# A change to a kernel

A Trainium2 kernel in Tile for eight cores. Each change is traced through the code before it is run; then its result is given, and at the end why.

## The inputs

From the reference program:

~~~python
kernel_name = 'mk_adaln_d2_jaxref_r8_5f5e69'
~~~

The reference program's inputs, by name, type and shape, before any split over the cores:

~~~text
L0_attn_X: bfloat16 [32, 256, 128]
L0_attn_W_q: bfloat16 [128, 128]
L0_attn_W_k: bfloat16 [128, 128]
L0_attn_W_v: bfloat16 [128, 128]
L0_attn_b_q: bfloat16 [128]
L0_attn_b_k: bfloat16 [128]
L0_attn_b_v: bfloat16 [128]
L0_ffn_w_gate: bfloat16 [352, 128]
L0_ffn_w_up: bfloat16 [352, 128]
L0_ffn_w_down: bfloat16 [128, 352]
L0_c: bfloat16 [32, 128]
L0_wmod: bfloat16 [128, 768]
L1_attn_qkv_kernel: bfloat16 [128, 384]
L1_attn_qkv_bias: bfloat16 [1, 384]
L1_ffn_gate_w: bfloat16 [8, 128]
L1_ffn_w1: bfloat16 [8, 128, 704]
L1_ffn_w2: bfloat16 [8, 704, 128]
L1_ffn_w3: bfloat16 [8, 128, 704]
L1_c: bfloat16 [32, 128]
L1_wmod: bfloat16 [128, 768]
~~~

## The kernel

This version passes the check below. Lines that stand in the diff are not repeated here, as marked.

~~~python
import concourse.bass as bass
import concourse.tile as tile
from concourse import mybir
F32 = mybir.dt.float32
F16 = mybir.dt.float16
BF = mybir.dt.bfloat16
I32 = mybir.dt.int32
ALU = mybir.AluOpType
AF = mybir.ActivationFunctionType
AX = mybir.AxisListType
GRID_K = float(0.19 ** 0.5 * 2 ** 11)
GRID_C = float(1.05 * 2 ** 22)
ALL8 = ("core_a", "core_b", "hbm")
def input_shard_spec():
    return {
        "L0_attn_X": (ALL8, None, None),
        "L0_c": (ALL8, None),
        "L1_c": (ALL8, None),
    }
def bc(ap, dim, n):
    shp = list(ap.shape)
    a = ap.unsqueeze(dim)
    shp.insert(dim, n)
    return a.to_broadcast(shp)
def kernel(tc, ins, outs):
    nc = tc.nc
    V, A, G, PE, SP = nc.vector, nc.scalar, nc.gpsimd, nc.tensor, nc.sync
    import contextlib
    es = contextlib.ExitStack()
    with es:
        es.enter_context(nc.allow_low_precision(reason="16-bit operands"))
        es.enter_context(nc.allow_non_contiguous_dma(reason="small strided loads"))
        cst = es.enter_context(tc.tile_pool(name="cst", bufs=1))
# ... lines 34 to 51 stand in the diff
        bq_b = stp.tile([128, 2], BF, name="bq_b")
        for i, k in enumerate(("q", "k")):
            SP.dma_start(out=bq_b[:, i:i + 1], in_=ins["L0_attn_b_" + k][:].rearrange("(d o) -> d o", o=1))
        bv_b = cst.tile([1, 128], BF, name="bv_b")
        SP.dma_start(out=bv_b[:], in_=ins["L0_attn_b_v"][:].rearrange("(o d) -> o d", o=1))
        wgu_b = stp.tile([88, 8, 128], BF, name="wgu_b")
        SP.dma_start(out=wgu_b[:, 0:4, :], in_=ins["L0_ffn_w_gate"][:, :].rearrange("(c p) d -> p c d", p=88))
        SP.dma_start(out=wgu_b[:, 4:8, :], in_=ins["L0_ffn_w_up"][:, :].rearrange("(c p) d -> p c d", p=88))
        wd_b = stp.tile([128, 352], BF, name="wd_b")
        SP.dma_start(out=wd_b[:], in_=ins["L0_ffn_w_down"][:, :])
        SP.dma_start(out=wm_b[:, 1, :], in_=ins["L1_wmod"][:, :])
        wqkv_b = stp.tile([128, 384], BF, name="wqkv_b")
        SP.dma_start(out=wqkv_b[:], in_=ins["L1_attn_qkv_kernel"][:, :])
        b1_b = stp.tile([128, 3], BF, name="b1_b")
        for i in range(3):
            SP.dma_start(out=b1_b[:, i:i + 1], in_=ins["L1_attn_qkv_bias"][:, :].rearrange("o (j t e) -> t j e o", j=16, t=3)[i].flatten_outer_dims() if False else
                         ins["L1_attn_qkv_bias"][:, :].rearrange("o (j t e) -> t j (e o)", j=16, t=3)[i], allow_slow_non_contiguous=True)
        gwT = cst.tile([128, 4], BF, name="gwT")
        SP.dma_start(out=gwT[:], in_=ins["L1_ffn_gate_w"][0:4, :].rearrange("e d -> d e"), allow_slow_non_contiguous=True)
        w1 = cst.tile([128, 4, 704], BF, name="w1")
        w3 = cst.tile([128, 4, 704], BF, name="w3")
        w2 = cst.tile([128, 22, 128], BF, name="w2")
        for e in range(4):
            SP.dma_start(out=w1[:, e, :], in_=ins["L1_ffn_w1"][e])
            SP.dma_start(out=w3[:, e, :], in_=ins["L1_ffn_w3"][e])
        for e in range(4):
            ep, o = divmod(e, 2)
            base = ep * 11 + o * 5
            SP.dma_start(out=w2[:, base:base + 5, :], in_=ins["L1_ffn_w2"][e, 0:640, :].rearrange("(c p) d -> p c d", p=128))
            SP.dma_start(out=w2[64 * o:64 * o + 64, ep * 11 + 10, :], in_=ins["L1_ffn_w2"][e, 640:704, :])
        idf = cst.tile([128, 128], F32, name="idf")
        G.memset(idf[:], 1.0)
        G.affine_select(out=idf[:], in_=idf[:], compare_op=ALU.is_equal, fill=0.0, base=0, pattern=[[-1, 128]], channel_multiplier=1)
        idh = cst.tile([128, 128], F16, name="idh")
        V.tensor_copy(out=idh[:], in_=idf[:])
        idb = cst.tile([128, 128], BF, name="idb")
        V.tensor_copy(out=idb[:], in_=idf[:])
        mkf = stp.tile([128, 64], F32, name="mkf")
        G.iota(mkf[:], pattern=[[1, 16], [16, 4]], base=0, channel_multiplier=0, allow_small_or_imprecise_dtypes=True)
        tpf = stp.tile([128, 1], F32, name="tpf")
        pti = stp.tile([128, 3], I32, name="pti")
        G.iota(pti[:, 0:1], pattern=[[0, 1]], base=0, channel_multiplier=1)
        V.tensor_scalar(out=pti[:, 1:2], in0=pti[:, 0:1], scalar1=3, scalar2=4, op0=ALU.bitwise_and, op1=ALU.logical_shift_left)
        V.tensor_scalar(out=pti[:, 2:3], in0=pti[:, 0:1], scalar1=2, scalar2=15, op0=ALU.logical_shift_right, op1=ALU.bitwise_and)
# ... lines 96 to 142 stand in the diff
        V.tensor_scalar(out=bqf[:, 0:1], in0=bqf[:, 0:1], scalar1=qsc, scalar2=None, op0=ALU.mult)
        w1q = cst.tile([128, 3, 16, 8], BF, name="w1q")
        G.tensor_copy(out=w1q[:], in_=wqkv_b[:].rearrange("p (j t e) -> p t j e", j=16, t=3))
        b1f = cst.tile([128, 3], F32, name="b1f")
# ... lines 147 to 161 stand in the diff
            V.reciprocal(out=iv, in_=sc)
# ... lines 163 to 193 stand in the diff
        X2 = X3 = X1
        OUT = cst.tile([128, 8, 128], BF, name="OUT")
        def ln_stats(src, T):
            st = sm.tile([128, T, 6], F32, tag="st", name="st")
            for t in range(T):
                V.bn_stats(out=st[:, t, :], in_=src[:, t, :])
            mv = sm.tile([128, 6, T], F32, tag="mv", name="mv")
            V.tensor_tensor(out=mv[:, 0, :], in0=st[:, :, 1], in1=st[:, :, 4], op=ALU.subtract)
            V.tensor_tensor(out=mv[:, 1, :], in0=st[:, :, 1], in1=st[:, :, 4], op=ALU.add)
            V.tensor_tensor(out=mv[:, 2, :], in0=st[:, :, 2], in1=st[:, :, 5], op=ALU.add)
            V.tensor_tensor(out=mv[:, 0, :], in0=mv[:, 0, :], in1=mv[:, 0, :], op=ALU.mult)
            V.scalar_tensor_tensor(out=mv[:, 2, :], in0=mv[:, 0, :], scalar=32.0, in1=mv[:, 2, :], op0=ALU.mult, op1=ALU.add)
            V.tensor_scalar(out=mv[:, 2, :], in0=mv[:, 2, :], scalar1=1.0 / 128, scalar2=1e-5, op0=ALU.mult, op1=ALU.add)
# ... lines 207 to 313 stand in the diff
            for t in range(4):
                A.activation(out=xn[:, t, :], in_=src[:, t, :], func=AF.Identity, scale=rstd[:, t:t + 1], bias=nmr[:, t:t + 1])
            pt = bank(P, "ptl", (128, 512), F16)
            for t in range(4):
                PE.transpose(pt[:, t * 128:(t + 1) * 128], xn[:, t, :], idh[:])
            for b in range(2):
                bb = 2 * P + b
                V.tensor_scalar(out=dst[:, b * 256:(b + 1) * 256], in0=pt[:, b * 256:(b + 1) * 256],
                                scalar1=FM[1][:, sl, bb:bb + 1], scalar2=FM[1][:, sh, bb:bb + 1], op0=ALU.mult, op1=ALU.add)
        def l1_attn(P):
            t0 = 4 * P
            hT = wk.tile([128, 512], F16, tag="hTh", name="hTa")
            ln_to_T(X2[:, t0:t0 + 4, :], P, 0, 1, hT)
            qd = wk.tile([128, 3, 512], F16, tag="qd", bufs=1, name="qd")
            for i in range(3):
                pq = bank(P, "pq1")
                PE.matmul(pq[:], lhsT=w1q[:, i, :, :], rhs=hT[:], start=True, stop=True)
                A.activation(out=qd[:, i, :], in_=pq[:], func=AF.Identity, scale=1.0 / 16 if i == 0 else 1.0, bias=b1f[:, i:i + 1])
            dq = dr.tile([3, 128, 512], F16, tag="dq", name="dq")
            SP.dma_start(out=dq[:].rearrange("i p t -> p i t"), in_=qd[:])
            qt = QKVT[P]
            for g in range(4):
# ... lines 336 to 342 stand in the diff
            for q8 in range(4):
                pvt = bank(P, "pvt", (128, 8, 128), F16)
                for u in range(8):
                    hk = q8 * 8 + u
# ... lines 347 to 353 stand in the diff
            for hu in range(2):
                p1s, p2s = [], []
# ... lines 356 to 362 stand in the diff
                    for hl in range(4):
                        hh = hu * 4 + hl
                        s1 = bank(P, "s1")
                        for k in range(4):
                            n = (4 - k) * 64
                            for ab in range(2):
                                g = gp * 2 + ab
                                lw = kr[32 * g:32 * g + 8, 0, hh * 4 + k, :, :].rearrange("e j r -> e (j r)")
                                rv = qt[32 * g:32 * g + 8, 0, :, hh * 16 + 4 * k:hh * 16 + 16].rearrange("e j (c r) -> e c j r", r=4)
                                if k == 2:
                                    o = s2[64 * ab:64 * ab + 64, hl, :]
                                else:
                                    o = s1[64 * ab:64 * ab + 64, offs[k]:offs[k] + n]
                                PE.matmul(o, lhsT=lw, rhs=rv, start=True, stop=True)
                        A.activation(out=p1[:, hl, :], in_=s1[:], func=AF.Exp)
                    A.activation(out=p2[:], in_=s2[:], func=AF.Exp)
                    p1v = p1[:, :, 0:128].rearrange("p h (a s) -> p h a s", a=2)
# ... lines 380 to 386 stand in the diff
                        hl = h2 * 2 + hq
                        hh = hu * 4 + hl
                        for k in range(4):
                            n = (4 - k) * 64
                            for g in range(4):
                                gp, ab = divmod(g, 2)
                                if k == 2:
                                    rv = p2s[gp][64 * ab:64 * ab + 64, hl, :]
                                else:
                                    rv = p1s[gp][64 * ab:64 * ab + 64, hl, offs[k]:offs[k] + n]
                                c0 = ((hh * 4 + k) * 4 + g) * 16
                                PE.matmul(av[32 * g:32 * g + 32, hq, 256 - n:256], lhsT=vp[64 * ab:64 * ab + 64, c0:c0 + 32], rhs=rv, start=(k == 0), stop=(k == 3))
# ... lines 399 to 414 stand in the diff
                V.scalar_tensor_tensor(out=on[:, c], in0=oT[:, 0, c], scalar=FM[1][:, 2, 2 * P + b:2 * P + b + 1], in1=rs[:, c], op0=ALU.mult, op1=ALU.mult)
            pt = bank(P, "ptx")
            for t in range(4):
                PE.transpose(pt[:, t * 128:(t + 1) * 128], on[:, t * 128:(t + 1) * 128], idf[:])
            V.tensor_tensor(out=X3[:, t0:t0 + 4, :], in0=pt[:].rearrange("p (t d) -> p t d", t=4), in1=X2[:, t0:t0 + 4, :], op=ALU.add)
        def l1_moe(P):
            t0 = 4 * P
            hT = wk.tile([128, 512], F16, tag="hTh", name="hTm")
            ln_to_T(X3[:, t0:t0 + 4, :], P, 3, 4, hT)
            pl = bank(P, "pl")
            for t in range(4):
                PE.matmul(pl[:, t * 4:t * 4 + 4], lhsT=hT[:, t * 128:(t + 1) * 128], rhs=gwT[:], start=True, stop=True)
            lg = sm.tile([128, 4, 4], F32, tag="lg", name="lg")
            V.tensor_copy(out=lg[:], in_=pl[:, 0:16].rearrange("p (t e) -> p t e", e=4))
            rk = sm.tile([128, 4, 4], F32, tag="rk", name="rk")
            cm = sm.tile([128, 4, 3], F32, tag="cm", name="cm")
            V.memset(rk[:, :, 0:1], 3.0)
            V.memset(rk[:, :, 1:2], 2.0)
            V.memset(rk[:, :, 2:3], 1.0)
            V.memset(rk[:, :, 3:4], 0.0)
            for d in (1, 2, 3):
                n = 4 - d
                V.tensor_tensor(out=cm[:, :, 0:n], in0=lg[:, :, 0:n], in1=lg[:, :, d:4], op=ALU.is_ge)
                V.tensor_tensor(out=rk[:, :, 0:n], in0=rk[:, :, 0:n], in1=cm[:, :, 0:n], op=ALU.subtract)
                V.tensor_tensor(out=rk[:, :, d:4], in0=rk[:, :, d:4], in1=cm[:, :, 0:n], op=ALU.add)
            mx = sm.tile([128, 4], F32, tag="mx", name="mx")
            ex = sm.tile([128, 4, 4], F32, tag="ex", name="ex")
            V.tensor_scalar(out=rk[:], in0=rk[:], scalar1=1.5, scalar2=0.5, op0=ALU.is_lt, op1=ALU.mult)
            V.tensor_tensor(out=ex[:], in0=rk[:], in1=lg[:], op=ALU.mult)
            V.tensor_reduce(out=mx[:], in_=ex[:], axis=AX.X, op=ALU.add)
# ... lines 445 to 451 stand in the diff
            ht = wk.tile([128, 512], F16, tag="ht", name="ht")
            A.activation(out=ht[:], in_=pth[:], func=AF.Copy)
            xe = wk.tile([128, 4, 4, 128], F16, tag="xe", bufs=1, name="xe")
            for t in range(4):
                dg = wk.tile([128, 4, 128], F16, tag="dg", name="dg")
                for e in range(4):
                    G.tensor_scalar(out=dg[:, e, :], in0=idh[:], scalar1=ex[:, t, e:e + 1], scalar2=0.0, op0=ALU.mult, op1=ALU.add)
# ... lines 459 to 470 stand in the diff
                    e = 2 * ep + cc // 5
                    hc = (cc % 5) * 128
                    PE.matmul(pg[:], lhsT=w1[:, e, hc:hc + 128], rhs=hT[:], start=True, stop=True)
                    PE.matmul(pu[:], lhsT=w3[:, e, hc:hc + 128], rhs=xe[:, e, :, :], start=True, stop=True)
                else:
                    PE.matmul(pg[:], lhsT=wl[:, 0, ep, :], rhs=hT[:], start=True, stop=True)
                    for o in range(2):
                        PE.matmul(pu[64 * o:64 * o + 64, :], lhsT=wl[:, 1, ep, 64 * o:64 * o + 64], rhs=xe[:, 2 * ep + o, :, :], start=True, stop=True)
                sl = wk.tile([128, 512], F16, tag="sl", name="sl", bufs=2)
                A.activation(out=sl[:], in_=pg[:], func=AF.Silu)
# ... lines 481 to 488 stand in the diff
            for t in range(4):
                PE.transpose(pt[:, t * 128:(t + 1) * 128], ys[:, t * 128:(t + 1) * 128], idf[:])
            V.tensor_tensor(out=OUT[:, t0:t0 + 4, :], in0=pt[:].rearrange("p (t d) -> p t d", t=4), in1=X3[:, t0:t0 + 4, :], op=ALU.add)
        def exchange(P):
            with tc.collective(replica_groups=[list(range(8))], shared_outs=[every[P][:]], sems=1) as cc:
                (recv,) = cc.sems
                cc.remote_dma_broadcast_einops(every[P][:].rearrange("p r t d -> p r (t d)"), OUT[:, 4 * P:4 * P + 4, :].rearrange("p t d -> p (t d)"), remote_sem=recv, repeat="R p f -> S p R f")
                cc.wait_inc(recv, 16, acquire=[every[P][:]])
# ... lines 497 to 512 stand in the diff
        for P in range(2):
            q = late.tile([128, 3, 16, 128], F16, name=f"qkvt{P}")
            G.memset(q[:, 1:3, :, :], 0.0)
            QKVT.append(q)
            v = late.tile([128, 32 * 64 + 16], BF, name=f"vp{P}")
# ... lines 518 to 526 stand in the diff
~~~

## The check

Each version is built for the chip and then run in the instruction-level simulator with its race detector on. The run must end, and the outputs must be finite and agree with the reference within bounds. A version can fail by a data race, a semaphore race, a deadlock, NaN or inf, wrong values, a read of memory that it has not written, or a refusal by the build. The simulator fills memory that was never written with NaN and refuses most reads of bytes that still belong to an earlier tile. Tile gives a tile its slot at its first write; tiles of one tag take their slots in the order in which the code first writes them, while other ready work may be reordered; a deadlock over slots is found when the kernel is built.

## Change 1, to the kernel above

~~~diff
--- before.py
+++ after.py
@@ -34,18 +34,20 @@
         wk = es.enter_context(tc.tile_pool(name="wk", bufs=2))
         sm = es.enter_context(tc.tile_pool(name="sm", bufs=4))
         dr = es.enter_context(tc.tile_pool(name="dr", bufs=2, space=bass.MemoryType.DRAM))
-        ps = es.enter_context(tc.tile_pool(name="ps", bufs=4, space=bass.MemoryType.PSUM))
+        ps = es.enter_context(tc.tile_pool(name="ps", bufs=8, space=bass.MemoryType.PSUM))
         stc = contextlib.ExitStack()
         stp = stc.enter_context(tc.tile_pool(name="stp", bufs=1))
         def bank(P, name, shape=(128, 512), dt=F32):
-            return ps.tile(list(shape), dt, tag=f"g{P}", name=name)
+            return ps.tile(list(shape), dt, tag="g", name=name)
         xb = cst.tile([128, 8, 128], BF, name="xb")
-        SP.dma_start(out=xb[:], in_=ins["L0_attn_X"][:, :, :].flatten_outer_dims().rearrange("(t p) d -> p t d", p=128))
+        xv = ins["L0_attn_X"][:, :, :].flatten_outer_dims().rearrange("(t p) d -> p t d", p=128)
         cT = stp.tile([128, 2, 4], BF, name="cT")
+        wm_b = stp.tile([128, 2, 768], BF, name="wm_b")
         SP.dma_start(out=cT[:, 0, :], in_=ins["L0_c"][:, :].rearrange("b d -> d b"), allow_slow_non_contiguous=True)
+        A.dma_start(out=xb[:, 0:2, :], in_=xv[:, 0:2, :])
+        SP.dma_start(out=wm_b[:, 0, :], in_=ins["L0_wmod"][:, :])
         SP.dma_start(out=cT[:, 1, :], in_=ins["L1_c"][:, :].rearrange("b d -> d b"), allow_slow_non_contiguous=True)
-        wm_b = stp.tile([128, 2, 768], BF, name="wm_b")
-        SP.dma_start(out=wm_b[:, 0, :], in_=ins["L0_wmod"][:, :])
+        SP.dma_start(out=xb[:, 2:8, :], in_=xv[:, 2:8, :])
         wq_b = stp.tile([128, 3, 128], BF, name="wq_b")
         for i, k in enumerate(("q", "k", "v")):
             SP.dma_start(out=wq_b[:, i, :], in_=ins["L0_attn_W_" + k][:, :])
@@ -96,47 +98,58 @@
         V.tensor_tensor(out=tpf[:], in0=pti[:, 1:2], in1=pti[:, 2:3], op=ALU.add)
         mk = cst.tile([128, 64], BF, name="mk")
         V.tensor_scalar(out=mk[:], in0=mkf[:], scalar1=tpf[:, 0:1], scalar2=None, op0=ALU.is_ge)
-        oh = stp.tile([4, 4, 128], F32, name="oh")
-        G.memset(oh[:], 1.0)
-        G.affine_select(out=oh[:], in_=oh[:], compare_op=ALU.is_equal, fill=0.0, base=0, pattern=[[-1, 4], [0, 128]], channel_multiplier=1)
+        ohf = stp.tile([12, 3, 4, 128], F32, name="ohf")
+        G.memset(ohf[:], 1.0)
+        G.affine_select(out=ohf[:], in_=ohf[:], compare_op=ALU.is_equal, fill=0.0, base=0, pattern=[[-4, 3], [-1, 4], [0, 128]], channel_multiplier=1)
+        oh = stp.tile([12, 4, 128], BF, name="oh")
+        G.tensor_tensor(out=oh[:], in0=ohf[:, 0], in1=ohf[:, 1], op=ALU.add)
+        G.tensor_tensor(out=oh[:], in0=oh[:], in1=ohf[:, 2], op=ALU.add)
         ones1 = cst.tile([1, 128], BF, name="ones1")
         G.memset(ones1[:], 1.0)
-        sT = stp.tile([128, 2, 4], F32, name="sT")
-        A.activation(out=sT[:], in_=cT[:], func=AF.Tanh, scale=0.5)
-        V.scalar_tensor_tensor(out=sT[:], in0=sT[:], scalar=1.0, in1=cT[:], op0=ALU.add, op1=ALU.mult)
-        V.tensor_scalar(out=sT[:], in0=sT[:], scalar1=0.5, scalar2=None, op0=ALU.mult)
-        wm = stp.tile([128, 2, 768], F32, name="wm")
-        A.activation(out=wm[:, 0, :], in_=wm_b[:, 0, :], func=AF.Copy)
-        G.tensor_copy(out=wm[:, 1, :], in_=wm_b[:, 1, :])
-        FM = []
-        for l in range(2):
+        def split3(src, dst, shape):
+            r = stp.tile(shape, F32, name="r3")
+            V.tensor_copy(out=dst(0), in_=src)
+            V.tensor_tensor(out=r[:], in0=src, in1=dst(0), op=ALU.subtract)
+            V.tensor_copy(out=dst(1), in_=r[:])
+            V.tensor_tensor(out=r[:], in0=r[:], in1=dst(1), op=ALU.subtract)
+            V.tensor_copy(out=dst(2), in_=r[:])
+        FM = [cst.tile([128, 6, 4], F32, name=f"fm{l}") for l in range(2)]
+        def modulation(l):
+            sT = stp.tile([128, 4], F32, name="sT")
+            A.activation(out=sT[:], in_=cT[:, l, :], func=AF.Tanh, scale=0.5)
+            V.scalar_tensor_tensor(out=sT[:], in0=sT[:], scalar=1.0, in1=cT[:, l, :], op0=ALU.add, op1=ALU.mult)
+            V.tensor_scalar(out=sT[:], in0=sT[:], scalar1=0.5, scalar2=None, op0=ALU.mult)
+            s3 = stp.tile([128, 3, 4], BF, name="s3")
+            split3(sT[:], lambda i: s3[:, i, :], [128, 4])
             pf = bank(1, "pf")
             for c in range(6):
-                PE.matmul(pf[:, c * 4:(c + 1) * 4], lhsT=wm[:, l, c * 128:(c + 1) * 128], rhs=sT[:, l, :], start=True, stop=True)
-            fm = cst.tile([128, 6, 4], F32, name=f"fm{l}")
-            V.tensor_copy(out=fm[:], in_=pf[:, 0:24].rearrange("p (c b) -> p c b", b=4))
-            V.tensor_scalar(out=fm[:, 1, :], in0=fm[:, 1, :], scalar1=1.0, scalar2=None, op0=ALU.add)
-            V.tensor_scalar(out=fm[:, 4, :], in0=fm[:, 4, :], scalar1=1.0, scalar2=None, op0=ALU.add)
-            for c in (2, 5):
-                sg = sm.tile([128, 4], F32, tag="sg", name="sg")
-                V.tensor_scalar(out=sg[:], in0=fm[:, c, :], scalar1=0.0, scalar2=2.0, op0=ALU.is_ge, op1=ALU.mult)
-                ab = sm.tile([128, 4], F32, tag="ab", name="ab")
-                V.scalar_tensor_tensor(out=ab[:], in0=fm[:, c, :], scalar=-1.0, in1=fm[:, c, :], op0=ALU.mult, op1=ALU.max)
-                V.tensor_scalar(out=ab[:], in0=ab[:], scalar1=0.25, scalar2=None, op0=ALU.max)
-                V.scalar_tensor_tensor(out=fm[:, c, :], in0=sg[:], scalar=-1.0, in1=ab[:], op0=ALU.add, op1=ALU.mult)
-            FM.append(fm)
-        rowp = bank(1, "rowp")
-        rows = stp.tile([4, 4, 128], F32, name="rows")
-        for i, c in enumerate((2, 3, 4, 5)):
-            PE.transpose(rowp[0:4, i * 128:(i + 1) * 128], FM[0][:, c, :], idf[:])
-        V.tensor_copy(out=rows[:], in_=rowp[0:4, :].rearrange("p (c d) -> p c d", c=4))
+                PE.matmul(pf[:, c * 12:(c + 1) * 12], lhsT=wm_b[:, l, c * 128:(c + 1) * 128], rhs=s3[:], start=True, stop=True)
+            fm = FM[l]
+            V.tensor_reduce(out=fm[:], in_=pf[:, 0:72].rearrange("p (c i b) -> p c b i", i=3, b=4), axis=AX.X, op=ALU.add)
+            f2 = fm[:, 1:5:3, :]
+            V.tensor_scalar(out=f2, in0=f2, scalar1=1.0, scalar2=None, op0=ALU.add)
+            f2 = fm[:, 2:6:3, :]
+            sg = stp.tile([128, 2, 4], F32, name="sg")
+            V.tensor_scalar(out=sg[:], in0=f2, scalar1=0.0, scalar2=2.0, op0=ALU.is_ge, op1=ALU.mult)
+            ab = stp.tile([128, 2, 4], F32, name="ab")
+            V.scalar_tensor_tensor(out=ab[:], in0=f2, scalar=-1.0, in1=f2, op0=ALU.mult, op1=ALU.max)
+            V.tensor_scalar(out=ab[:], in0=ab[:], scalar1=0.25, scalar2=None, op0=ALU.max)
+            V.scalar_tensor_tensor(out=f2, in0=sg[:], scalar=-1.0, in1=ab[:], op0=ALU.add, op1=ALU.mult)
         MB = cst.tile([128, 4, 4, 128], F32, name="MB")
-        for b in range(4):
-            pb = bank(1, "pb")
-            PE.matmul(pb[:], lhsT=oh[:, b, :], rhs=rows[:], start=True, stop=True)
-            A.activation(out=MB[:, :, b, :], in_=pb[:].rearrange("p (c d) -> p c d", c=4), func=AF.Copy)
+        def mod_rows():
+            f3 = stp.tile([128, 4, 3, 4], BF, name="f3")
+            split3(FM[0][:, 2:6, :], lambda i: f3[:, :, i, :], [128, 4, 4])
+            rowp = bank(1, "rowp", (12, 4, 128), BF)
+            rows = stp.tile([12, 4, 128], BF, name="rows")
+            for c in range(4):
+                PE.transpose(rowp[:, c, :], f3[:, c, :, :].rearrange("p i b -> p (i b)"), idb[:])
+            V.tensor_copy(out=rows[:], in_=rowp[:])
+            for b in range(4):
+                pb = bank(1, "pb")
+                PE.matmul(pb[:], lhsT=oh[:, b, :], rhs=rows[:], start=True, stop=True)
+                A.activation(out=MB[:, :, b, :], in_=pb[:].rearrange("p (c d) -> p c d", c=4), func=AF.Copy)
         wqf = cst.tile([128, 3, 128], F32, name="wqf")
-        V.tensor_copy(out=wqf[:], in_=wq_b[:])
+        G.tensor_copy(out=wqf[:], in_=wq_b[:])
         bqf = cst.tile([128, 2], F32, name="bqf")
         V.tensor_copy(out=bqf[:], in_=bq_b[:])
         qsc = float(128 ** -0.5)
@@ -147,15 +160,16 @@
         V.tensor_copy(out=b1f[:], in_=b1_b[:])
         V.tensor_scalar(out=b1f[:, 0:1], in0=b1f[:, 0:1], scalar1=1.0 / 16, scalar2=None, op0=ALU.mult)
         wl = cst.tile([128, 2, 2, 128], BF, name="wl")
-        for ep in range(2):
-            for o in range(2):
-                G.tensor_copy(out=wl[:, 0, ep, 64 * o:64 * o + 64], in_=w1[:, 2 * ep + o, 640:704])
-                G.tensor_copy(out=wl[:, 1, ep, 64 * o:64 * o + 64], in_=w3[:, 2 * ep + o, 640:704])
+        def moe_weights():
+            for ep in range(2):
+                for o in range(2):
+                    G.tensor_copy(out=wl[:, 0, ep, 64 * o:64 * o + 64], in_=w1[:, 2 * ep + o, 640:704])
+                    G.tensor_copy(out=wl[:, 1, ep, 64 * o:64 * o + 64], in_=w3[:, 2 * ep + o, 640:704])
         def quant(src, dst, P, nb, st, bf16_src=False, twice=False, en=None, em=None):
             en, em = en or V, em or V
             n = nb * 16
             s3 = src.rearrange("p (b k) -> p b k", k=16)
-            am = wk.tile([128, 3, 64], F32, tag=f"qam{st}", name="am")[:P]
+            am = wk.tile([128, 3, 64], F32, tag="qam", bufs=3, name="am")[:P]
             sc, iv, am = am[:, 0, 0:nb], am[:, 1, 0:nb], am[:, 2, 0:nb]
             V.tensor_reduce(out=am, in_=s3, axis=AX.X, op=ALU.max, apply_absolute_value=True)
             V.tensor_scalar(out=sc, in0=am, scalar1=1.0 / 6.0, scalar2=2e-12 if twice else 1e-12, op0=ALU.mult, op1=ALU.max)
@@ -163,31 +177,32 @@
             if bf16_src:
                 V.tensor_scalar(out=iv, in0=iv, scalar1=1.0 - 2.0 ** -20, scalar2=None, op0=ALU.mult)
             G.tensor_scalar(out=sc, in0=sc, scalar1=-0.5 if twice else -1.0, scalar2=0.0, op0=ALU.mult, op1=ALU.add)
-            xn = wk.tile([128, 704], F32, tag=f"qxn{st}", bufs=1, name="xn")[:P, 0:n]
+            xn = wk.tile([128, 704], F32, tag="qxn", bufs=2, name="xn")[:P, 0:n]
             en.tensor_tensor(out=xn.rearrange("p (b k) -> p b k", k=16), in0=s3, in1=bc(iv, 2, 16), op=ALU.mult)
-            sq = wk.tile([128, 704], F32, tag=f"qsq{st}", bufs=1, name="sq")[:P, 0:n]
+            sq = wk.tile([128, 704], F32, tag="qsq", bufs=2, name="sq")[:P, 0:n]
             A.activation(out=sq, in_=xn, func=AF.Square, scale=GRID_K)
             V.scalar_tensor_tensor(out=xn, in0=sq, scalar=GRID_C, in1=xn, op0=ALU.add, op1=ALU.add)
-            nq = wk.tile([128, 704], F16, tag=f"qnq{st}", bufs=1, name="nq")[:P, 0:n]
+            nq = wk.tile([128, 704], F16, tag="qnq", bufs=2, name="nq")[:P, 0:n]
             V.scalar_tensor_tensor(out=nq, in0=sq, scalar=GRID_C, in1=xn, op0=ALU.add, op1=ALU.subtract)
             em.tensor_tensor(out=dst.rearrange("p (b k) -> p b k", k=16), in0=nq.rearrange("p (b k) -> p b k", k=16), in1=bc(sc, 2, 16), op=ALU.mult)
-        wguq = stp.tile([88, 8, 128], F32, name="wguq")
-        for h in range(2):
-            quant(wgu_b[:, 4 * h:4 * h + 4, :].rearrange("p c d -> p (c d)"), wguq[:, 4 * h:4 * h + 4, :].rearrange("p c d -> p (c d)"), 88, 32, 1, True, em=G)
-        wdq = stp.tile([128, 32 + 352], F16, name="wdq")
-        quant(wd_b[:], wdq[:, 32:384], 128, 22, 1, True, em=G)
         wgT = cst.tile([128, 704], F32, name="wgT")
-        for h in range(2):
-            pw = bank(1, "pw")
-            for c in range(4):
-                PE.transpose(pw[:, c * 88:(c + 1) * 88], wguq[:, h * 4 + c, :], idf[0:88, 0:88])
-            A.activation(out=wgT[:, h * 352:(h + 1) * 352], in_=pw[:, 0:352], func=AF.Copy)
         wdT = cst.tile([128, 3, 128], F16, name="wdT")
-        pwd = bank(1, "pwd", (128, 3, 128), F16)
-        for c, k0 in enumerate((0, 128, 224)):
-            PE.transpose(pwd[:, c, :], wdq[:, 32 + k0:32 + k0 + 128], idh[:])
-        A.activation(out=wdT[:], in_=pwd[:], func=AF.Copy)
-        G.memset(wdT[0:32, 2, :], 0.0)
+        def ffn_weights():
+            wguq = stp.tile([88, 8, 128], F32, name="wguq")
+            for h in range(2):
+                quant(wgu_b[:, 4 * h:4 * h + 4, :].rearrange("p c d -> p (c d)"), wguq[:, 4 * h:4 * h + 4, :].rearrange("p c d -> p (c d)"), 88, 32, 1, True, em=G)
+            wdq = stp.tile([128, 32 + 352], F16, name="wdq")
+            quant(wd_b[:], wdq[:, 32:384], 128, 22, 1, True, em=G)
+            for h in range(2):
+                pw = bank(1, "pw")
+                for c in range(4):
+                    PE.transpose(pw[:, c * 88:(c + 1) * 88], wguq[:, h * 4 + c, :], idf[0:88, 0:88])
+                A.activation(out=wgT[:, h * 352:(h + 1) * 352], in_=pw[:, 0:352], func=AF.Copy)
+            pwd = bank(1, "pwd", (128, 3, 128), F16)
+            for c, k0 in enumerate((0, 128, 224)):
+                PE.transpose(pwd[:, c, :], wdq[:, 32 + k0:32 + k0 + 128], idh[:])
+            A.activation(out=wdT[:], in_=pwd[:], func=AF.Copy)
+            G.memset(wdT[0:32, 2, :], 0.0)
         mhalf = cst.tile([128, 4], F32, name="mhalf")
         G.memset(mhalf[:], -0.5)
         X1 = cst.tile([128, 8, 128], F32, name="X1")
@@ -207,107 +222,94 @@
             G.tensor_tensor(out=mv[:, 4, :], in0=mv[:, 2, :], in1=mhalf[:, 0:T], op=ALU.pow)
             V.scalar_tensor_tensor(out=mv[:, 5, :], in0=mv[:, 1, :], scalar=-0.5, in1=mv[:, 4, :], op0=ALU.mult, op1=ALU.mult)
             return mv[:, 4, :], mv[:, 5, :]
-        def l0_attn(P):
-            t0 = 4 * P
-            rstd, nmr = ln_stats(xb[:, t0:t0 + 4, :], 4)
-            xn = wk.tile([128, 4, 128], F32, tag=f"f{P}", bufs=7, name="xn0")
-            for t in range(4):
+        def ft(name, shape=(128, 256), dt=F32):
+            return wk.tile(list(shape), dt, tag="f", bufs=24, name=name)
+        def l0_attn(b):
+            t0 = 2 * b
+            rstd, nmr = ln_stats(xb[:, t0:t0 + 2, :], 2)
+            xn = ft("xn0", (128, 2, 128))
+            for t in range(2):
                 A.activation(out=xn[:, t, :], in_=xb[:, t0 + t, :], func=AF.Identity, scale=rstd[:, t:t + 1], bias=nmr[:, t:t + 1])
-            pt = bank(P, "pt")
-            for t in range(4):
+            pt = bank(0, "pt", (128, 256))
+            for t in range(2):
                 PE.transpose(pt[:, t * 128:(t + 1) * 128], xn[:, t, :], idf[:])
-            hT = wk.tile([128, 512], F32, tag=f"f{P}", bufs=7, name="hT0")
-            for b in range(2):
-                V.tensor_scalar(out=hT[:, b * 256:(b + 1) * 256], in0=pt[:, b * 256:(b + 1) * 256],
-                                scalar1=FM[0][:, 1, 2 * P + b:2 * P + b + 1], scalar2=FM[0][:, 0, 2 * P + b:2 * P + b + 1], op0=ALU.mult, op1=ALU.add)
+            hT = ft("hT0")
+            V.tensor_scalar(out=hT[:], in0=pt[:], scalar1=FM[0][:, 1, b:b + 1], scalar2=FM[0][:, 0, b:b + 1], op0=ALU.mult, op1=ALU.add)
+            qk = []
+            pq = bank(0, "pq", (128, 2, 256))
+            for i in range(2):
+                PE.matmul(pq[:, i, :], lhsT=wqf[:, i, :], rhs=hT[:], start=True, stop=True)
+                o = ft("qk")
+                A.activation(out=o[:], in_=pq[:, i, :], func=AF.Identity, scale=qsc if i == 0 else 1.0, bias=bqf[:, i:i + 1])
+                qk.append(o)
             yield
-            qk = []
-            for i in range(2):
-                pq = bank(P, "pq")
-                PE.matmul(pq[:], lhsT=wqf[:, i, :], rhs=hT[:], start=True, stop=True)
-                o = wk.tile([128, 512], F32, tag=f"f{P}", bufs=7, name="qk")
-                A.activation(out=o[:], in_=pq[:], func=AF.Identity, scale=qsc if i == 0 else 1.0, bias=bqf[:, i:i + 1])
-                qk.append(o)
-            pv = bank(P, "pv")
-            for t in range(4):
-                PE.matmul(pv[:, t * 128:(t + 1) * 128], lhsT=hT[:, t * 128:(t + 1) * 128], rhs=wqf[:, 2, :], start=True, stop=False)
-                PE.matmul(pv[:, t * 128:(t + 1) * 128], lhsT=ones1[:], rhs=bv_b[:], start=False, stop=True)
-            vt = wk.tile([128, 2, 2, 128], F32, tag=f"f{P}", bufs=7, name="vt0")
-            V.tensor_tensor(out=vt[:], in0=pv[:].rearrange("p (b t d) -> p b t d", b=2, t=2), in1=bc(MB[:, 0, 2 * P:2 * P + 2, :], 2, 2), op=ALU.mult)
-            yield
-            for b in range(2):
-                pS = bank(P, "pS")
+            pv = bank(0, "pv", (128, 2, 128))
+            for t in range(2):
+                PE.matmul(pv[:, t, :], lhsT=hT[:, t * 128:(t + 1) * 128], rhs=wqf[:, 2, :], start=True, stop=False)
+                PE.matmul(pv[:, t, :], lhsT=ones1[:], rhs=bv_b[:], start=False, stop=True)
+            vt = ft("vt0", (128, 2, 128))
+            V.tensor_tensor(out=vt[:], in0=pv[:], in1=bc(MB[:, 0, b, :], 1, 2), op=ALU.mult)
+            pS = bank(0, "pS", (128, 2, 256))
+            for i in range(2):
+                PE.matmul(pS[:, i, :], lhsT=qk[0][:, i * 128:(i + 1) * 128], rhs=qk[1][:], start=True, stop=True)
+            nm = sm.tile([128, 2], F32, tag="nm", name="nm")
+            V.tensor_reduce(out=nm[:], in_=pS[:], axis=AX.X, op=ALU.max, negate=True)
+            ss = sm.tile([128, 2], F32, tag="ss", name="ss")
+            pe = [ft("pe") for _ in range(2)]
+            for i in range(2):
+                A.activation(out=pe[i][:], in_=pS[:, i, :], func=AF.Exp, bias=nm[:, i:i + 1], accum_out=ss[:, i:i + 1])
+            V.reciprocal(out=ss[:], in_=ss[:])
+            pT = bank(0, "pT", (128, 2, 256))
+            pts = [ft("pts") for _ in range(2)]
+            for tcb in range(2):
                 for i in range(2):
-                    c0 = b * 256 + i * 128
-                    PE.matmul(pS[:, i * 256:(i + 1) * 256], lhsT=qk[0][:, c0:c0 + 128], rhs=qk[1][:, b * 256:(b + 1) * 256], start=True, stop=True)
-                nm = sm.tile([128, 2], F32, tag="nm", name="nm")
-                V.tensor_reduce(out=nm[:], in_=pS[:].rearrange("p (i t) -> p i t", i=2), axis=AX.X, op=ALU.max, negate=True)
-                ss = sm.tile([128, 2], F32, tag="ss", name="ss")
-                pe = wk.tile([128, 2, 256], F32, tag=f"f{P}", bufs=7, name="pe")
-                for i in range(2):
-                    A.activation(out=pe[:, i, :], in_=pS[:, i * 256:(i + 1) * 256], func=AF.Exp, bias=nm[:, i:i + 1], accum_out=ss[:, i:i + 1])
-                V.reciprocal(out=ss[:], in_=ss[:])
-                yield
-                pT = bank(P, "pT")
+                    PE.transpose(pT[:, tcb, i * 128:(i + 1) * 128], pe[i][:, tcb * 128:(tcb + 1) * 128], idf[:])
+                A.activation(out=pts[tcb][:], in_=pT[:, tcb, :], func=AF.Copy)
+            po = bank(0, "po", (128, 2, 128))
+            for i in range(2):
                 for tcb in range(2):
-                    for i in range(2):
-                        PE.transpose(pT[:, tcb * 256 + i * 128:tcb * 256 + (i + 1) * 128], pe[:, i, tcb * 128:(tcb + 1) * 128], idf[:])
-                pts = wk.tile([128, 2, 256], F32, tag=f"f{P}", bufs=7, name="pts")
-                A.activation(out=pts[:], in_=pT[:].rearrange("p (i t) -> p i t", i=2), func=AF.Copy)
-                po = bank(P, "po")
-                for i in range(2):
-                    for tcb in range(2):
-                        PE.matmul(po[:, i * 128:(i + 1) * 128], lhsT=pts[:, tcb, i * 128:(i + 1) * 128], rhs=vt[:, b, tcb, :], start=(tcb == 0), stop=(tcb == 1))
-                for i in range(2):
-                    tt = t0 + 2 * b + i
-                    V.scalar_tensor_tensor(out=X1[:, tt, :], in0=po[:, i * 128:(i + 1) * 128], scalar=ss[:, i:i + 1], in1=xb[:, tt, :], op0=ALU.mult, op1=ALU.add)
-                yield
-        def l0_ffn(P):
-            t0 = 4 * P
-            rstd, nmr = ln_stats(X1[:, t0:t0 + 4, :], 4)
-            xn = wk.tile([128, 2, 2, 128], F32, tag=f"f{P}", bufs=7, name="xn1")
-            for t in range(4):
-                A.activation(out=xn[:, t // 2, t % 2, :], in_=X1[:, t0 + t, :], func=AF.Identity, scale=rstd[:, t:t + 1], bias=nmr[:, t:t + 1])
-            G.tensor_tensor(out=xn[:], in0=xn[:], in1=bc(MB[:, 2, 2 * P:2 * P + 2, :], 2, 2), op=ALU.mult)
-            G.tensor_tensor(out=xn[:], in0=xn[:], in1=bc(MB[:, 1, 2 * P:2 * P + 2, :], 2, 2), op=ALU.add)
-            hq = wk.tile([128, 512], F32, tag=f"f{P}", bufs=7, name="hq")
-            quant(xn[:].rearrange("p b t d -> p (b t d)"), hq[:], 128, 32, P)
-            pt = bank(P, "pt1")
-            for t in range(4):
+                    PE.matmul(po[:, i, :], lhsT=pts[tcb][:, i * 128:(i + 1) * 128], rhs=vt[:, tcb, :], start=(tcb == 0), stop=(tcb == 1))
+            for i in range(2):
+                V.scalar_tensor_tensor(out=X1[:, t0 + i, :], in0=po[:, i, :], scalar=ss[:, i:i + 1], in1=xb[:, t0 + i, :], op0=ALU.mult, op1=ALU.add)
+        def l0_ffn(b):
+            t0 = 2 * b
+            rstd, nmr = ln_stats(X1[:, t0:t0 + 2, :], 2)
+            xn = ft("xn1", (128, 2, 128))
+            for t in range(2):
+                A.activation(out=xn[:, t, :], in_=X1[:, t0 + t, :], func=AF.Identity, scale=rstd[:, t:t + 1], bias=nmr[:, t:t + 1])
+            G.tensor_tensor(out=xn[:], in0=xn[:], in1=bc(MB[:, 2, b, :], 1, 2), op=ALU.mult)
+            G.tensor_tensor(out=xn[:], in0=xn[:], in1=bc(MB[:, 1, b, :], 1, 2), op=ALU.add)
+            hq = ft("hq")
+            quant(xn[:].rearrange("p t d -> p (t d)"), hq[:], 128, 16, 0, em=G)
+            pt = bank(0, "pt1", (128, 256))
+            for t in range(2):
                 PE.transpose(pt[:, t * 128:(t + 1) * 128], hq[:, t * 128:(t + 1) * 128], idf[:])
-            hT = wk.tile([128, 512], F32, tag=f"f{P}", bufs=7, name="hT1")
+            hT = ft("hT1")
             A.activation(out=hT[:], in_=pt[:], func=AF.Copy)
-            yield
-            for tp in range(2):
-                h2 = wk.tile([128, 2, 352], F32, tag=f"h2{P}", name="h2", bufs=1)
-                for i in range(2):
-                    t = 2 * tp + i
-                    pg = bank(P, "pg")
-                    pu = bank(P, "pu")
-                    PE.matmul(pg[:, 0:352], lhsT=hT[:, t * 128:(t + 1) * 128], rhs=wgT[:, 0:352], start=True, stop=True)
-                    PE.matmul(pu[:, 0:352], lhsT=hT[:, t * 128:(t + 1) * 128], rhs=wgT[:, 352:704], start=True, stop=True)
-                    sg = wk.tile([128, 352], F32, tag="sg", name="sgf")
-                    A.activation(out=sg[:], in_=pg[:, 0:352], func=AF.Tanh, scale=0.5)
-                    V.scalar_tensor_tensor(out=sg[:], in0=sg[:], scalar=1.0, in1=pg[:, 0:352], op0=ALU.add, op1=ALU.mult)
-                    V.tensor_tensor(out=h2[:, i, :], in0=sg[:], in1=pu[:, 0:352], op=ALU.mult)
-                yield
-                h2q = wk.tile([128, 2, 352], F16, tag="h2q", name="h2q")
-                quant(h2[:].rearrange("p i k -> p (i k)"), h2q[:].rearrange("p i k -> p (i k)"), 128, 44, P, twice=True)
-                yield
-                pf = bank(P, "pffn", (128, 256))
-                for i in range(2):
-                    t = 2 * tp + i
-                    ph = bank(P, "ph", (128, 3, 128), F16)
-                    for c, k0 in enumerate((0, 128, 224)):
-                        PE.transpose(ph[:, c, :], h2q[:, i, k0:k0 + 128], idh[:])
-                    hk = wk.tile([128, 3, 128], F16, tag="hk", name="hk")
-                    A.activation(out=hk[:], in_=ph[:], func=AF.Copy)
-                    for c in range(3):
-                        PE.matmul(pf[:, i * 128:(i + 1) * 128], lhsT=hk[:, c, :], rhs=wdT[:, c, :], start=(c == 0), stop=(c == 2))
-                tm = wk.tile([128, 2, 128], F32, tag="tm", name="tm")
-                V.tensor_tensor(out=tm[:], in0=pf[:].rearrange("p (t d) -> p t d", t=2), in1=bc(MB[:, 3, 2 * P + tp, :], 1, 2), op=ALU.mult)
-                G.tensor_tensor(out=X2[:, t0 + 2 * tp:t0 + 2 * tp + 2, :], in0=tm[:], in1=X1[:, t0 + 2 * tp:t0 + 2 * tp + 2, :], op=ALU.add)
-                yield
+            h2 = wk.tile([128, 2, 352], F32, tag="h2", name="h2")
+            for t in range(2):
+                pg = bank(0, "pg")
+                pu = bank(0, "pu")
+                PE.matmul(pg[:, 0:352], lhsT=hT[:, t * 128:(t + 1) * 128], rhs=wgT[:, 0:352], start=True, stop=True)
+                PE.matmul(pu[:, 0:352], lhsT=hT[:, t * 128:(t + 1) * 128], rhs=wgT[:, 352:704], start=True, stop=True)
+                sg = wk.tile([128, 352], F32, tag="sg", name="sgf")
+                A.activation(out=sg[:], in_=pg[:, 0:352], func=AF.Tanh, scale=0.5)
+                V.scalar_tensor_tensor(out=sg[:], in0=sg[:], scalar=1.0, in1=pg[:, 0:352], op0=ALU.add, op1=ALU.mult)
+                V.tensor_tensor(out=h2[:, t, :], in0=sg[:], in1=pu[:, 0:352], op=ALU.mult)
+            h2q = wk.tile([128, 2, 352], F16, tag="h2q", name="h2q")
+            quant(h2[:].rearrange("p i k -> p (i k)"), h2q[:].rearrange("p i k -> p (i k)"), 128, 44, 0, twice=True, em=G)
+            pf = bank(0, "pffn", (128, 256))
+            for i in range(2):
+                ph = bank(0, "ph", (128, 3, 128), F16)
+                for c, k0 in enumerate((0, 128, 224)):
+                    PE.transpose(ph[:, c, :], h2q[:, i, k0:k0 + 128], idh[:])
+                hk = wk.tile([128, 3, 128], F16, tag="hk", name="hk")
+                A.activation(out=hk[:], in_=ph[:], func=AF.Copy)
+                for c in range(3):
+                    PE.matmul(pf[:, i * 128:(i + 1) * 128], lhsT=hk[:, c, :], rhs=wdT[:, c, :], start=(c == 0), stop=(c == 2))
+            tm = ft("tm", (128, 2, 128))
+            V.tensor_tensor(out=tm[:], in0=pf[:].rearrange("p (t d) -> p t d", t=2), in1=bc(MB[:, 3, b, :], 1, 2), op=ALU.mult)
+            G.tensor_tensor(out=X2[:, t0:t0 + 2, :], in0=tm[:], in1=X1[:, t0:t0 + 2, :], op=ALU.add)
         def ln_to_T(src, P, sh, sl, dst):
             rstd, nmr = ln_stats(src, 4)
             xn = wk.tile([128, 4, 128], F16, tag="xnh", name="xnh")
@@ -336,7 +338,6 @@
                 SP.dma_start(out=qt[32 * g:32 * g + 8, :, :, :].rearrange("e i j t -> e (i j) t"),
                              in_=dq[:].rearrange("i (j e) t -> e (i j) t", e=8)[:, :, g * 128:(g + 1) * 128])
             vp = VP[P]
-            yield
             kr = wk.tile([128, 2, 32, 16, 4], F16, tag="kr", name="kr", bufs=2)
             for i in range(2):
                 G.tensor_copy(out=kr[:, i, :, :, :], in_=qt[:, 1 + i, :, :].rearrange("p j (k r) -> p k j r", r=4))
@@ -347,7 +348,6 @@
                     for a in range(2):
                         PE.transpose(pvt[64 * a:64 * a + 64, u, :], kr[:, 1, hk, :, :].rearrange("p j r -> p (j r)"), idh[:])
                 V.tensor_copy(out=vp[:, 0:2048].rearrange("p (u g e) -> p u g e", g=4, e=16)[:, q8 * 8:(q8 + 1) * 8, :, 0:8], in_=pvt[:].rearrange("p u (g e) -> p u g e", g=4)[:, :, :, 0:8])
-            yield
             os_ = wk.tile([128, 16, 128], BF, tag="os", bufs=1, name="os")
             mk4 = bc(mk[:], 1, 4)
             offs = {3: 0, 0: 64, 1: 320}
@@ -356,7 +356,6 @@
                 for gp in range(2):
                     p1 = wk.tile([128, 4, 512], BF, tag="p1", name="p1")
                     p2 = wk.tile([128, 4, 128], BF, tag="p2", name="p2")
-                    yield
                     p1s.append(p1)
                     p2s.append(p2)
                     s2 = bank(P, "s2", (128, 4, 128))
@@ -380,7 +379,6 @@
                     V.tensor_tensor(out=p1v, in0=p1v, in1=bc(mk4, 2, 2), op=ALU.mult)
                     V.tensor_tensor(out=p1[:, :, 320:384], in0=p1[:, :, 320:384], in1=mk4, op=ALU.mult)
                     V.tensor_tensor(out=p2[:, :, 0:64], in0=p2[:, :, 0:64], in1=mk4, op=ALU.mult)
-                yield
                 for h2 in range(2):
                     av = bank(P, "av", (128, 2, 256))
                     for hq in range(2):
@@ -399,16 +397,14 @@
                     hb = (hu * 4 + h2 * 2) * 16
                     V.tensor_copy(out=os_[:, :, hb:hb + 32].rearrange("p j (c r) -> p c j r", r=4),
                                   in_=av[:].rearrange("p h (c j r) -> p (h c) j r", c=4, r=4))
-            yield
             do = dr.tile([16, 16, 4, 128], BF, tag="do", name="do")
             for g in range(4):
                 SP.dma_start(out=do[:, :, g, :].rearrange("j o t -> o j t"), in_=os_[32 * g:32 * g + 16, :, :])
             oT = wk.tile([128, 2, 512], BF, tag="oT", name="oT")
             for i in range(2):
                 SP.dma_start(out=oT[:, i, :], in_=do[:, 8 * i:8 * i + 8, :, :].rearrange("j e g t -> j e (g t)"))
-            yield
-            on = wk.tile([128, 512], F32, tag=f"f{P}", bufs=7, name="on")
-            rs = wk.tile([128, 512], F32, tag=f"f{P}", bufs=7, name="rs")
+            on = wk.tile([128, 512], F32, tag="f2", bufs=3, name="on")
+            rs = wk.tile([128, 512], F32, tag="f2", bufs=3, name="rs")
             V.reciprocal(out=rs[:], in_=oT[:, 1, :])
             for b in range(2):
                 c = slice(b * 256, (b + 1) * 256)
@@ -445,7 +441,6 @@
             V.tensor_tensor(out=ex[:], in0=lg[:], in1=bc(mx[:], 2, 4), op=ALU.subtract)
             A.activation(out=ex[:], in_=ex[:], func=AF.Tanh)
             V.scalar_tensor_tensor(out=ex[:], in0=ex[:], scalar=1.0, in1=rk[:], op0=ALU.add, op1=ALU.mult)
-            yield
             pth = bank(P, "pth", (128, 512), F16)
             for t in range(4):
                 PE.transpose(pth[:, t * 128:(t + 1) * 128], hT[:, t * 128:(t + 1) * 128], idh[:])
@@ -459,12 +454,9 @@
                 px = bank(P, "px")
                 PE.matmul(px[:], lhsT=ht[:, t * 128:(t + 1) * 128], rhs=dg[:], start=True, stop=True)
                 V.tensor_copy(out=xe[:, :, t, :], in_=px[:].rearrange("p (e k) -> p e k", e=4))
-            yield
             py = bank(P, "py")
             for c in range(22):
                 ep, cc = divmod(c, 11)
-                if c % 4 == 3:
-                    yield
                 pg = bank(P, "pgm")
                 pu = bank(P, "pum")
                 if cc < 10:
@@ -481,8 +473,7 @@
                 hm = wk.tile([128, 512], F16, tag="hm", name="hm", bufs=3)
                 V.tensor_tensor(out=hm[:], in0=sl[:], in1=pu[:], op=ALU.mult)
                 PE.matmul(py[:], lhsT=w2[:, c, :], rhs=hm[:], start=(c == 0), stop=(c == 21))
-            yield
-            ys = wk.tile([128, 512], F32, tag=f"f{P}", bufs=7, name="ys")
+            ys = wk.tile([128, 512], F32, tag="f2", bufs=3, name="ys")
             for b in range(2):
                 A.activation(out=ys[:, b * 256:(b + 1) * 256], in_=py[:, b * 256:(b + 1) * 256], func=AF.Copy, scale=FM[1][:, 5, 2 * P + b:2 * P + b + 1])
             pt = bank(P, "pty")
@@ -497,16 +488,21 @@
             ov = outs[0][:, :, :].flatten_outer_dims().rearrange("(r q t p) d -> q p r t d", r=8, q=2, t=4)[P]
             for r in range(8):
                 SP.dma_start(out=ov[:, r], in_=every[P][:, r])
-        def run(*gens):
-            gens = list(gens)
-            while gens:
-                for g in list(gens):
-                    try:
-                        next(g)
-                    except StopIteration:
-                        gens.remove(g)
-        run(l0_attn(0))
-        run(l0_ffn(0), l0_attn(1))
+        modulation(0)
+        at = [l0_attn(b) for b in range(4)]
+        next(at[0])
+        mod_rows()
+        next(at[0], None)
+        next(at[1])
+        next(at[1], None)
+        ffn_weights()
+        modulation(1)
+        l0_ffn(0)
+        next(at[2])
+        next(at[2], None)
+        l0_ffn(1)
+        next(at[3])
+        next(at[3], None)
         stc.close()
         late = es.enter_context(tc.tile_pool(name="late", bufs=1, reuse_waits="tile"))
         QKVT, VP = [], []
@@ -518,9 +514,12 @@
             G.memset(v[:], 1.0)
             VP.append(v)
         every = [late.tile([128, 8, 4, 128], BF, name=f"every{P}") for P in range(2)]
-        run(l1_attn(0), l0_ffn(1))
-        run(l1_attn(1))
-        run(l1_moe(0))
+        l1_attn(0)
+        l0_ffn(2)
+        l0_ffn(3)
+        moe_weights()
+        l1_attn(1)
+        l1_moe(0)
         exchange(0)
-        run(l1_moe(1))
+        l1_moe(1)
         exchange(1)
~~~

### Trace

1. Hunks in the diff's order.
- PSUM pool `ps`: `bufs=4` with tags `g0`/`g1` becomes `bufs=8` with one tag `g`. The `xb` load is split over the A and SP queues, and `wm_b` moves up.
- `oh` becomes a 12-row BF one-hot built from `ohf`. `split3`, `modulation(l)` and `mod_rows()` replace the FP32 code. `wqf` is now copied on G.
- `wl` goes into `moe_weights()`. `quant` tags become `qam` (3), `qxn`, `qsq`, `qnq` (2 each). `ffn_weights()` wraps the weight quantisation.
- `l0_attn(b)` and `l0_ffn(b)` work per batch, with tag `f` (24 slots of 1 KiB).
- Every `yield` in L1 goes, and `on`, `rs`, `ys` use tag `f2` (3). The schedule at the end is rewritten.

2. PSUM space: 8 slots of 2 KiB are the 16 KiB per partition that the Trainium skill's PSUM page gives. The largest tiles, `(128,512)` F32 and `(128,8,128)` F16, are 2048 bytes each. It fits exactly.

3. SBUF at the `late` peak, in bytes.
- `wk`: quant tags 2304+5632+5632+2816 = 16384; `f` 24576; `sg`, `h2`, `h2q`, `hk` 12800; `xnh`, `hTh`, `qd` 7168; `kr` 16384; `p1`, `p2`, `os`, `oT` 18432; `f2` 6144; `ht`, `xe`, `dg`, `sl`, `hm` 13312. The sum is 115200.
- `cst`: `xb`, `bv_b`, `gwT` 2336; `w1`, `w3`, `w2` 16896; identities, `mk`, `ones1`, `fm` 1600; `MB` 8192; `wqf`, `bqf`, `w1q`, `b1f`, `wl` 3392; `wgT`, `wdT`, `mhalf` 3616; `X1`, `OUT` 6144. The sum is 42176.
- `sm`, padded to 32 bytes per tile, is 544×4 = 2176. `late` is 24576+8256+16384 = 49216.
- The total is 208768 against about 208 KiB = 212992. It fits, and `wk` is 768 bytes smaller than before. `stp`, about 21 KiB, precedes `late` and is smaller.

4. Does the one-hot match its rows? `pattern=[[-4, 3], [-1, 4], [0, 128]], channel_multiplier=1` keeps 1.0 where p = 4i+b. Summing over i gives `oh[p,b,:]` = 1 for p = b, 4+b, 8+b. The transpose input is `f3[:, c, :, :].rearrange("p i b -> p (i b)")`, so its row is 4i+b too. For b=1, rows 1, 5, 9 are added: the three pieces of batch 1. In `rows`, c=0..3 stands for FM 2..5, the order the old `enumerate((2, 3, 4, 5))` gave, so `MB[:, 0..3]` keep their meaning.

5. `split3`: r = src − bf16(src), then the second piece, then the remainder. Three 8-bit significands cover essentially the fp32 one. `wm_b` and `oh` are exact in BF and accumulation is FP32, so values stay near the old ones. For `pf`, c writes columns 12c..12c+11 (0..11, 24..35, 60..71) in (i b) order; the view `"p (c i b) -> p c b i"` reduced over X gives `[128,6,4]`. `fm[:, 1:5:3]` picks 1 and 4; `2:6:3` picks 2 and 5. These are the same chunks as before.

6. Operand legality. `rowp` is BF and so are `f3` and `idb`; the skill says a transpose writes the input dtype uncast, and a 2-byte transpose needs aligned even runs. Each is 128 elements starting at c·256 bytes, so every pair is an aligned word. The new G operations (`oh`, `wqf`, `em=G` with `nq`/`sc`/`hq`) have SBUF operands only. `vt` and `tm` take a single PSUM input on V.

7. Accumulation bits. In `pv`, t=0 runs start then stop before t=1 starts, so a clear by t=1 hits a finished sum. `po` closes i=0 (tcb 0, 1) before i=1. `pffn` closes i=0 before i=1. `pf`, `pq`, `pS` are single matmuls. No two groups are open in one bank.

8. Bank sharing in one tile: in `pq`, A reads slice 0 while PE could write slice 1; `pT` is alike. Both accesses belong to one tile and Tile orders same-bank pairs of two engines. Different live tiles hold different 2 KiB slots.

9. Can tag `g` deadlock? Code order matters. `at[0]` stops at `yield` with `pt` and `pq` already read out, so `mod_rows` starts with no open bank. In `l1_attn`, `s2` lives across four `s1` tiles. In `l1_moe`, `py` gets its slot at the c=0 product and stays through c=21 while `pgm`/`pum` turn over. At most about four need be live together, under 8, and no first write needs the slot of a tile whose last read comes later with all the other slots held.

10. Tag `f`: one `l0_attn` writes xn0, hT0, two qk, vt0, two pe, two pts = 9; an ffn writes 4. Only one generator is ever open, so 24 suffice. `f2`: `on`, `rs`, then `ys`; each is consumed in its own function. `quant` needs one of each of its tags at a time.

11. `stp` tiles reused by both `modulation` calls (`sT`, `s3`, `r3`, `sg`, `ab`): all readers of l=0 stand before l=1's writes. `r3` also has shape `[128,4,4]`, 64 bytes at most. `FM` names differ (`fm0`, `fm1`), as the old code's did.

12. Are any calls now silent no-ops? A remaining `yield` would turn `l1_attn(0)` into an unused generator. The diff removes six from `l1_attn` and four from `l1_moe`; the printed lines between hold none. `l0_ffn` has none. `l0_attn` has one, driven by `next(at[b])` and `next(at[b], None)`; the second runs to the end.

13. Producers before readers.
- `MB`: `mod_rows()` stands between the two halves of `at[0]`, ahead of `vt`.
- `wgT`/`wdT`: `ffn_weights()` precedes `l0_ffn(0)`.
- FM[1]: `modulation(1)` precedes `l1_attn(0)`.
- X2 tiles 0..3: `l0_ffn(0)`, `l0_ffn(1)` precede `l1_attn(0)`; 4..7 come from ffn 2 and 3 before `l1_attn(1)`.
- X1 4..7: `at[2]` and `at[3]` finish before `stc.close()`. `wl`: `moe_weights()` precedes `l1_moe(0)`.
- `xb` 0:2 and 2:8 are both loaded.

14. Is anything of `stp` read after `stc.close()`? `l0_ffn(2)` and `(3)` use `X1`, `MB`, `wgT`, `wdT`, `idf`, `idh`, `mhalf` (all `cst`), `wk` and `sm`. `moe_weights` uses `w1`, `w3`, `wl`, also `cst`. `l1_attn` uses `w1q` and `b1f` from `cst`. Nothing of `stp` is read late, and `late` tiles wait by `reuse_waits="tile"`.

15. The exchange lines and their order relative to `l1_moe` are unchanged; only the generator wrapper is gone.

16. No fault is met in the trace. The riskiest new access is the 12-row broadcast through `oh` and `rows`, closed by the affine pattern p = 4i+b agreeing with `(i b)`. Second is the space margin, closed by 208768 under 212992. The forecast is a pass, the remaining doubt being a builder rule about the three-dimensional `affine_select` pattern or stepped slices.

Verdict before the run: it passes the check (chance of passing: 86 in 100).

### Result

The version passed the check.

## Why change 1 passed

A near version read memory that it had not written, or went out of bounds:

~~~text
concourse.bass_interp.WorkerFailure: Worker process crashed during simulation: 1 (exit code 1), 2 (exit code 1), 3 (exit code 1), 4 (exit code 1), 5 (exit code 1), 6 (exit code 1), 7 (exit code 1), 8 (exit code 1)
Worker 1 raised RuntimeError: Attempt to read data for sbuf tensor MB_188 (id: 32) accessed memory that's uninitialized
(The other workers' errors are in this exception's `raised`, and on stderr.)
~~~

From that version to this one:

~~~diff
--- before.py
+++ after.py
@@ -243,4 +243,5 @@
                 A.activation(out=o[:], in_=pq[:, i, :], func=AF.Identity, scale=qsc if i == 0 else 1.0, bias=bqf[:, i:i + 1])
                 qk.append(o)
+            yield
             pv = bank(0, "pv", (128, 2, 128))
             for t in range(2):
@@ -489,13 +490,18 @@
                 SP.dma_start(out=ov[:, r], in_=every[P][:, r])
         modulation(0)
-        l0_attn(0)
+        at = [l0_attn(b) for b in range(4)]
+        next(at[0])
         mod_rows()
-        l0_attn(1)
+        next(at[0], None)
+        next(at[1])
+        next(at[1], None)
         ffn_weights()
         modulation(1)
         l0_ffn(0)
-        l0_attn(2)
+        next(at[2])
+        next(at[2], None)
         l0_ffn(1)
-        l0_attn(3)
+        next(at[3])
+        next(at[3], None)
         stc.close()
         late = es.enter_context(tc.tile_pool(name="late", bufs=1, reuse_waits="tile"))
~~~

The easiest place to break is `MB`. It used to be filled by code that ran before any layer function was called; now only `mod_rows()` fills it, and `l0_attn` reads it in `in1=bc(MB[:, 0, b, :], 1, 2)`. Tile takes dependencies from the order in which the code traces accesses, so a read traced ahead of its write gets no wait on that write.

The single `yield` in `l0_attn`, placed before `pv`, keeps this right. `next(at[0])` traces the transposes and the `pq` products and stops; `mod_rows()` then traces the writes of `MB`; `next(at[0], None)` traces the `vt` product that reads them.

The near version had no `yield` there and called `l0_attn(0)` whole before `mod_rows()`. Its message, "sbuf tensor MB_188 (id: 32) accessed memory that's uninitialized", names the tile. The read is the `vt` line of `l0_attn(0)`, the only read of `MB` traced ahead of `mod_rows()`; the others stand in later `l0_attn` calls and in `l0_ffn`. The rule, that a reader must be traced after its writer, rests on the code and the message.

On a chip. No chip run of this version is shown, and a pass in the simulator leaves that open.

The trace in hindsight. The forecast was right. Step 13 decided it ("`mod_rows()` stands between the two halves of `at[0]`, ahead of `vt`"), with step 12 showing that the generators are driven to their end. Step 16 ranked the one-hot broadcast as the riskiest access, and the near run points to the order of `MB` instead.

Step 12's count holds: the six removed from `l1_attn` stand before `kr`, before `os_`, after `p2`, before the `h2` loop, before `do` and before `on`. Step 7 is too broad in "No two groups are open in one bank". It holds for the tiles that the step lists, but the unchanged `av` opens four groups at k=0, one for each `g`, before any of them stops. That is harmless, because each group writes its own 32-partition quadrant, so no group's start clears another's bits.

The result settles the doubt about the `affine_select` pattern and stepped slices.

To carry over. When setup code is moved into a function that is called between the parts of a consumer, check for each tile it fills that the call is traced before the first read, and that each generator's `yield` stands ahead of that read.
